# A change to a kernel

A Trainium2 kernel in raw Bass. Each change is traced through the code before it is run; then its result is given, and at the end why.

## The inputs

From the reference program:

~~~python
kernel_name = 'mk_decoder_preln_d1_seqx_r8_6e700e'
~~~

The reference program's inputs, by name, type and shape:

~~~text
x: float32 [2, 512, 128]
ctx_768: float32 [2, 77, 96]
L0_attn_W_qkv: float32 [384, 128]
L0_attn_W_o: float32 [128, 128]
L0_xattn_Wq: float32 [128, 128]
L0_xattn_bq: float32 [128]
L0_xattn_Wk: float32 [96, 128]
L0_xattn_bk: float32 [128]
L0_xattn_Wv: float32 [96, 128]
L0_xattn_bv: float32 [128]
L0_xattn_W1: float32 [128, 256]
L0_xattn_b1: float32 [256]
L0_xattn_W2: float32 [256, 128]
L0_xattn_b2: float32 [128]
L0_ffn_gate_w: float32 [128, 8]
L0_ffn_w1: float32 [8, 128, 512]
L0_ffn_w2: float32 [8, 512, 128]
~~~

## The kernel

This version passes the check below. Parts that the changes do not touch are left out, as marked.

~~~python
from contextlib import ExitStack
import numpy as np
import concourse.bass as bass
from concourse import mybir
F32 = mybir.dt.float32
BF16 = mybir.dt.bfloat16
F32R = mybir.dt.float32r
ALU = mybir.AluOpType
ACT = mybir.ActivationFunctionType
AX = mybir.AxisListType
P = 128
B, S, C, H = 2, 512, 128, 16
HD = C // H
NT = S // P
M, CT = 77, 96
MP = 80
E, CAP, FF = 8, 2 * S // 8, 512
NC = FF // P
G = 4
NG = H // G
SCALE = float(np.float32(HD ** -0.5))
EPS = 1e-5
PARTS = 3
SLOT_ROWS = PARTS * PARTS * HD
ALIBI = SLOT_ROWS
MAXROW = 96
ROWS = MAXROW + 2
VW = 32
def max_units(kind):
    if kind == "cross":
        return [(t, tuple(range(G)), M) for t in range(NT)]
    return ([(3, (h,), 4 * P) for h in range(G)] + [(2, (h,), 3 * P) for h in range(G)]
            + [(1, (0, 1), 2 * P), (1, (2, 3), 2 * P), (0, (0, 1, 2, 3), P)])
def exp_units(kind):
    if kind == "cross":
        return [(S * h, S, [(h, 0, 0, 0)]) for h in range(G)]
    units = []
    for a in (0, 2):
        for h in (a, a + 1):
            units.append((2 * S * h, S, [(h, 0, 0, 0)]))
            units.append((2 * S * h + S, S, [(h, 1, 0, 1), (h, 3, 3 * P, 3)]))
        units.append((2 * S * G + S * (a // 2), S, [(a, 2, 0, 2), (a + 1, 2, 2 * P, 2)]))
    return units
WEIGHT = {"score_slot": 0.85, "cross_slot": 0.85, "max": 0.6, "negmax": 1.0, "values": 0.9, "values_out": 0.6,
# ... lines 45 to 48 left out
VALUE_SLOTS = (2, 3, 5, 6, 7, 8, 9)
NEGROW_DELAY = 3
LEAD_UNITS = 6
def together(streams, requires, bank_users):
    clocks, places, order, done = [0.0] * len(streams), [0] * len(streams), [], {}
    holder = None
    while True:
        choice = None
        for i, stream in enumerate(streams):
            if places[i] == len(stream):
                continue
            entry = stream[places[i]][1]
            needs = requires.get(entry, [])
            if any(need not in done for need in needs):
                continue
            if holder and holder[0] != i and entry and entry[0] in bank_users["all"]:
                continue
            at = max([clocks[i]] + [done[need] for need in needs])
            if choice is None or at < choice[0]:
                choice = (at, i)
        if choice is None:
            break
        at, i = choice
        weight, entry = streams[i][places[i]]
        places[i] += 1
        clocks[i] = at + weight
        if entry:
            order.append(entry)
            done[entry] = clocks[i]
            if holder and holder[0] == i and entry[0] == holder[1]:
                holder = None
            if entry[0] in bank_users["held"]:
                holder = (i, bank_users["held"][entry[0]])
    assert all(p == len(stream) for p, stream in zip(places, streams))
    return order
def schedule():
    def weigh(*entries):
        return [(WEIGHT[entry[0]], entry) for entry in entries]
    def maxima(n):
        return weigh(*[("max", n, i) for i in range(len(max_units(KIND(n))))])
    def finish(n):
        return weigh(*[("values", n, j) for j in range(NT if KIND(n) == "self" else 1)], ("values_out", n)) \
            + [(WEIGHT["pause"], None)] + weigh(("output", n))
    def step(n, ahead=(), lead=0):
        entries = []
        add = entries.append
        slot = WEIGHT["score_slot" if KIND(n) == "self" else "cross_slot"]
        exp = [("scores", n, i) for i in range(len(exp_units(KIND(n))))]
        mx = [("max", m, i) for m in ahead for i in range(len(max_units(KIND(m))))][lead:]
        n_slots = max(len(exp), len(mx))
        chunks = [entry for _, entry in finish(n - 1)] if n not in FIRST else []
        for i in range(n_slots):
            if i < len(exp):
                add((slot, exp[i]))
            for _ in range(-(-len(mx) // (n_slots - i))):
                add((0 if i < len(exp) else slot, mx.pop(0)))
                m, last = entries[-1][1][1:]
                if last == len(max_units(KIND(m))) - 1:
                    add((0, ("negmax", m)))
                    pending.append([m, NEGROW_DELAY if KIND(n) == "self" else 1])
            if pending:
                pending[0][1] -= 1
                if pending[0][1] < 0:
                    add((0, ("negrow", pending.pop(0)[0])))
            if chunks and (i in VALUE_SLOTS if n_slots > 6 else i >= 1):
                add((0, chunks.pop(0)))
        entries.extend((slot / 2, c) for c in chunks)
        return entries
    def tail(b):
        return weigh(("onT", b), ("residual", b), ("sum", b), ("norm", b), ("xnT", 1, b), ("q2", b), ("q2parts", b),
                     ("q2read", b))
    def mlp(b):
        return weigh(("onT", B + b), ("hidden", b, 0), ("hidden", b, 1), ("mlp", b), ("sum", B + b),
                     ("norm", B + b), ("xnT", 2, b), ("gate", b), ("probs", b), ("choice", b))
    def selection(b):
        return weigh(*[("top", b, r) for r in range(ROUNDS)], ("slots", b), ("slotsT", b))
    def experts(b):
        first, last = b * E, (b + 1) * E
        entries = [("choose", first), ("gather", first), ("turn", first), ("choose", first + 1)]
        for k in range(first, last):
            entries.append(("experts_hidden", k))
            if k + 1 < last:
                entries.append(("gather", k + 1))
            if k + 2 < last:
                entries.append(("choose", k + 2))
            entries.append(("experts_out", k))
            if k > first:
                entries.append(("combine", k - 1))
            if k + 1 < last:
                entries.append(("turn", k + 1))
        entries += [("combine", last - 1), ("combined", b)]
        return [(WEIGHT["expert"], entry) for entry in entries]
    def beginning(n):
        return maxima(n) + weigh(("negmax", n)) + [(0, ("negrow", n))]
    pending = []
    attention = maxima(0) + weigh(("negmax", 0)) + maxima(1)[0:LEAD_UNITS]
    attention.insert(3 - LEAD_UNITS, (0, ("negrow", 0)))
    attention += step(0, [1, 2], LEAD_UNITS) + weigh(("context_keys",))
    for n in range(1, 2 * NG - 2):
        attention += step(n, [n + 2])
    attention += step(6) + step(7, [8, 9]) + step(8, [10]) + step(9, [11]) + step(10) + step(11) + finish(11)
    attention += beginning(12) + beginning(13) + step(12, [14]) + step(13, [15]) + step(14) + step(15) + finish(15)
    chains = [tail(b) + mlp(b) + selection(b) + weigh(("finish", b)) for b in range(B)]
    requires = {("onT", 0): [("output", 3)], ("onT", 1): [("output", 7)], ("max", 8, 0): [("q2read", 0)],
                ("max", 12, 0): [("q2read", 1)], ("onT", 2): [("output", 11), ("q2parts", 1)],
                ("onT", 3): [("output", 15), ("choice", 0)], ("weights", 0): [("output", 7)],
                ("choose", 0): [("slotsT", 0)], ("choose", E): [("slotsT", 1)],
                ("finish", 0): [("combined", 0)], ("finish", 1): [("combined", 1)],
                ("experts_hidden", 0): [("weights", 3)]}
    bank_users = {"held": {"residual": "sum", "mlp": "sum", "q2": "q2parts"},
                  "all": ("onT", "residual", "xnT", "q2", "hidden", "mlp", "gate", "choice", "slotsT", "finish")}
    return together([attention + experts(0) + experts(1)] + chains + [weigh(*[("weights", i) for i in range(4)])],
                    requires, bank_users)
GROUPS = [("self", b, g) for b in range(B) for g in range(NG)] + [("cross", b, g) for b in range(B) for g in range(NG)]
NGR = len(GROUPS)
ROUNDS = CAP // 8
FIRST = (0, 12)
def KIND(n):
    return GROUPS[n][0]
MX_FIRST, ST_FIRST = [0], [0]
for _kind, _, _ in GROUPS:
    MX_FIRST.append(MX_FIRST[-1] + len(max_units(_kind)))
    ST_FIRST.append(ST_FIRST[-1] + len(exp_units(_kind)))
def play(handlers):
    for what, *args in schedule():
        if what in handlers:
            handlers[what](*args)
def split(engine, link, parts, value, rest):
    link(engine.tensor_copy(parts[:, 0], value))
    link(engine.tensor_tensor(rest, value, parts[:, 0], ALU.subtract))
    link(engine.tensor_copy(parts[:, 1], rest))
    return engine.tensor_tensor(parts[:, 2], rest, parts[:, 1], ALU.subtract)
def decoder_block(nc, x, first, ctxw, late, rows, k_fixed, q_fixed, k2_fixed, mw1, mw2, out):
    MXB, STB = 3, 2
    ctx = ExitStack()
    with ctx:
        def sb(name, shape, dt=F32):
            return ctx.enter_context(nc.sbuf_tensor(name, shape, dt))
        def sem(name):
            return ctx.enter_context(nc.semaphore(name))
        def cut(tile, *widths):
            at, res = 0, []
            for w in widths:
                res.append(tile[:, at:at + w])
                at += w
            return res
        ps = [ctx.enter_context(nc.psum_tensor(f"bank{i}", [P, 512], F32)) for i in range(8)]
        mx_banks = [ps[2], ps[3], ps[7]]
        st_banks = [ps[4], ps[5]]
        pv_bank, tp_bank, tail_bank = ps[0], ps[1], ps[6]
        gather_banks, hid_banks, turn_bank, y_bank, comb_bank = [ps[2], ps[3]], [ps[5], ps[1]], ps[4], ps[7], ps[0]
        x_sb = sb("x_sb", [P, B, NT, C])
        xn = sb("xn", [P, B, NT, C])
        xnT = sb("xnT", [P, B, S])
        stats = sb("stats", [P, NT, 6])
        mv = sb("mv", [P, B * NT, 2])
# ... lines 205 to 225 left out
        V2s = sb("V2s", [M, B, H, VW])
        prob = [sb(f"prob{i}", [P, 5 * 2 * S]) for i in range(2)]
        nmax = [sb(f"nmax{i}", [P, NT, G]) for i in range(2)]
        nmp = [sb(f"nmp{i}", [P, NT, 2, G], BF16) for i in range(2)]
# ... lines 230 to 232 left out
        on = [sb(f"on{b}", [P, NT, C]) for b in range(B)]
        onT = [sb(f"onT{b}", [P, S]) for b in range(B)]
        mw1_sb = Ks[0][:].rearrange("p h s -> p (h s)").bitcast(F32).rearrange("p (e f) -> p e f", e=E)
        mw2_sb = Ks[1][:].rearrange("p h s -> p (h s)").bitcast(F32).rearrange("p (e c n) -> p e c n", e=E, c=NC)
        q32 = [Qs[b][:].rearrange("p h s -> p (h s)").bitcast(F32) for b in range(B)]
        h1 = [q32[b][:, 0:2 * S].rearrange("p (j s) -> p j s", j=2) for b in range(B)]
        work, sel, slot = ([q32[b][0:E, i * S:(i + 1) * S] for b in range(B)] for i in (2, 3, 4))
        ones = sb("ones", [E, S])
        top8 = sb("top8", [E, 8])
        gmax = sb("gmax", [P, NT])
        gsum = sb("gsum", [P, NT])
        pr = [sb(f"pr{b}", [P, NT, E]) for b in range(B)]
        pr_rest = sb("pr_rest", [P, NT, E])
        prs = [sb(f"prs{b}", [P, PARTS, NT, E], BF16) for b in range(B)]
        xns = [sb(f"xns{b}", [P, PARTS, NT, C], BF16) for b in range(B)]
        onehot = [sb(f"onehot{i}", [P, NT, CAP], BF16) for i in range(2)]
        scatter = [sb(f"scatter{i}", [P, S], F32R) for i in range(2)]
        ys = [sb(f"ys{i}", [P, 2, C], F32R) for i in range(2)]
        slT = [sb(f"slT{b}", [P, NT, E]) for b in range(B)]
        pslot = [sb(f"pslot{i}", [P, 1]) for i in range(2)]
        combT = [oT[b] for b in range(B)]
        hidden = [prob[0][:, i * S:(i + 1) * S] for i in range(2)]
        xin = [prob[1][:, i * CAP:(i + 1) * CAP] for i in range(2)]
        q_scr = [nc.dram_tensor(f"q_scr{i}", (PARTS, HD * H, S), BF16, kind="Internal").ap() for i in range(2 * B)]
        k_scr = [nc.dram_tensor(f"k_scr{b}", (PARTS, HD * H, S), BF16, kind="Internal").ap() for b in range(B)]
        k2_scr = nc.dram_tensor("k2_scr", (PARTS, HD * H, B * MP), BF16, kind="Internal").ap()
        s_x = [sem(f"s_x{b}") for b in range(B)]
        s_first = sem("s_first")
        s_ctxw = sem("s_ctxw")
        s_late = sem("s_late")
        s_moew = sem("s_moew")
        s_const = sem("s_const")
        s_fixed = [sem(f"s_fixed{b}") for b in range(B)]
        s_fixed2 = sem("s_fixed2")
        s_vpad = sem("s_vpad")
        s_dve = sem("s_dve")
        s_pool = sem("s_pool")
        s_identb = sem("s_identb")
        s_var = sem("s_var")
        s_rstd = sem("s_rstd")
        s_xn = sem("s_xn")
        s_centred = sem("s_centred")
# ... lines 275 to 321 left out
        s_slT = sem("s_slT")
        s_onehot = sem("s_onehot")
        s_gather = sem("s_gather")
        s_xin = sem("s_xin")
        s_pslot = sem("s_pslot")
        s_turn = sem("s_turn")
        s_scatter = sem("s_scatter")
        s_hid = sem("s_hid")
        s_gelu = sem("s_gelu")
        s_yp = sem("s_yp")
        s_yhi = sem("s_yhi")
        s_y = sem("s_y")
# ... lines 334 to 341 left out
        def _(sp):
            ROWS_OF_PART = PARTS * HD
            HALF = H // 2
            def write_q(i):
                sp.wait_ge(s_qparts, i + 1)
                sp.dma_start(q_scr[i].rearrange("p c s -> c p s"), qparts[i % 2][:]).then_inc(s_qscr, 16)
            def read_q(i, b):
                sp.wait_ge(s_qscr, 16 * (i + 1))
                if i >= B:
                    sp.wait_ge(s_st, ST_FIRST[NG * (b + 1)])
                for half in range(2):
                    for p in range(PARTS):
                        src = q_scr[i][p].rearrange("(d h) s -> d h s", d=HD)[:, HALF * half:HALF * (half + 1)]
                        src = src.rearrange("d h s -> d (h s)").unsqueeze(0).to_broadcast([PARTS, HD, HALF * S])
                        dst = Qs[b][ROWS_OF_PART * p:ROWS_OF_PART * (p + 1), HALF * half:HALF * (half + 1)]
                        sp.dma_start(dst.rearrange("p h s -> p (h s)"), src).then_inc(s_qstack[i][half], 16)
            def write_k(i, scr, width):
                sp.wait_ge(s_kparts[i], 1)
                sp.dma_start(scr.rearrange("p c s -> c p s"), kparts[i % 2][:, :, 0:width]).then_inc(s_kscr, 16)
            def read_k(i, tile, scr):
                sp.wait_ge(s_kscr, 16 * (i + 1))
                src = scr.rearrange("p (d h) s -> (p d) h s", d=HD)
                for half in range(2):
                    heads = slice(HALF * half, HALF * (half + 1))
                    for r in range(PARTS):
                        sp.dma_start(tile[ROWS_OF_PART * r:ROWS_OF_PART * (r + 1), heads], src[:, heads])\
                            .then_inc(s_kstack[i][half], 16)
# ... lines 369 to 386 left out
            read_k(1, Ks[1], k_scr[1])
            def negmax(n):
                kind, b, g = GROUPS[n]
                sp.wait_ge(s_nmT, n + 1)
                sp.dma_start(Qs[b][MAXROW:ROWS, G * g:G * g + G], nmT[n % 2][:]).then_inc(s_nmrow[n % 2], 16)
            def context_keys():
                sp.dma_start(K2s[SLOT_ROWS:ROWS], k2_fixed).then_inc(s_fixed2, 16)
                write_k(2, k2_scr, B * MP)
                read_k(2, K2s, k2_scr)
            def weights(i):
                if i == 0:
                    sp.wait_ge(s_st, ST_FIRST[B * NG])
                tile, src = ((mw1_sb, mw1), (mw2_sb, mw2))[i // 2]
                half = slice(i % 2 * (E // 2), (i % 2 + 1) * (E // 2))
                sp.dma_start(tile[:, half], src[:, half]).then_inc(s_moew, 16)
            def finish(b):
                sp.wait_ge(s_fin, b + 1)
                sp.dma_start(out.rearrange("b (t p) c -> p b t c", p=P)[:, b], x_sb[:, b]).then_inc(s_out, 16)
# ... lines 405 to 409 left out
        def _(pool):
            links = 0
            def link(ins):
                nonlocal links
                links += 1
                ins.then_inc(s_pool, 1)
                pool.wait_ge(s_pool, links)
            def rstd_of(n, b):
                pool.wait_ge(s_var, n + 1)
                pool.tensor_tensor(rstd[:, NT * b:NT * b + NT], veps[:, NT * b:NT * b + NT], neghalf[:],
                                   ALU.pow).then_inc(s_rstd, 1)
            link(pool.memset(neghalf[:], -0.5))
            pool.memset(V2s[:], 0.0).then_inc(s_vpad, 1)
            pool.memset(Vs[0][:], 0.0).then_inc(s_vpad, 1)
            rstd_of(0, 0)
            link(pool.memset(maskb[:], 0.0))
            pool.affine_select(out=maskb[:], in_=maskb[:], compare_op=ALU.is_ge, fill=-1e30, base=0,
                               pattern=[[-1, P]], channel_multiplier=1).then_inc(s_const, 1)
            pool.wait_ge(s_vpad, 2)
            pool.memset(V2s[:, :, :, HD:HD + 1], 1.0).then_inc(s_vpad, 1)
            pool.memset(Vs[0][:, :, :, HD:HD + 1], 1.0).then_inc(s_vpad, 1)
            rstd_of(1, 1)
            pool.memset(Vs[1][:], 0.0).then_inc(s_vpad, 1)
            pool.wait_ge(s_vpad, 5)
            pool.memset(Vs[1][:, :, :, HD:HD + 1], 1.0).then_inc(s_vpad, 1)
            for i, width in ((1, S), (2, B * MP)):
                pool.wait_ge(s_kfull, i + 1)
                if i == 2:
                    pool.wait_ge(s_kscr, 16)
                split(pool, link, kparts[i % 2][:, :, 0:width], full[2][:, 0:width], rest[2][:, 0:width])\
                    .then_inc(s_kparts[i], 1)
                pool.wait_ge(s_kparts[i], 1)
            link(pool.memset(ones[:], 1.0))
            def scores(n, i):
                if KIND(n) == "cross":
                    return
                at, width, blocks = exp_units("self")[i]
                pool.wait_ge(s_exp, ST_FIRST[n] + i + 1)
                nb = len(blocks)
                if nb == 1:
                    v = prob[n % 2][:, at:at + P].unsqueeze(1)
                else:
                    step = blocks[1][2]
                    v = prob[n % 2][:, at:at + S].rearrange("p (n s) -> p n s", s=P)[:, 0:step // P + 1:step // P, :]
                pool.affine_select(out=v, in_=v, compare_op=ALU.is_ge, fill=0.0, base=0,
                                   pattern=[[0, nb], [1, P]], channel_multiplier=-1).then_inc(s_causal, 1)
            def reciprocal_deviation(i):
                b = i % B
                rstd_of(B + i, b)
                if i < B:
                    if i == 0:
                        pool.wait_ge(s_late, 32)
                    pool.wait_ge(s_centred, i + 1)
                    pool.tensor_tensor(x_sb[:, b], x_sb[:, b], b2_sb.unsqueeze(1).to_broadcast([P, NT, C]), ALU.add)\
                        .then_inc(s_b2, 1)
            def split_tokens(ln, b):
                if ln == 2:
                    pool.wait_ge(s_norm, B + b + 1)
                    split(pool, link, xns[b], xn[:, b], rest[2][:].rearrange("p (t c) -> p t c", t=NT))\
                        .then_inc(s_xns, 1)
            def split_probs(b):
                pool.wait_ge(s_pr, b + 1)
                split(pool, link, prs[b], pr[b][:], pr_rest[:]).then_inc(s_prs, 1)
            play({"scores": scores, "xnT": split_tokens, "choice": split_probs,
                  "norm": reciprocal_deviation})
        @block.scalar
        def _(act):
            def copy_xnT(i, b, bank):
                act.wait_ge(s_xnTp, i + 1)
                act.copy(xnT[:, b], bank[:]).then_inc(s_xnT, 1)
            def copy_values(b):
                act.wait_ge(s_vp, b + 1)
                act.wait_ge(s_vpad, 4 + 2 * b)
                act.copy(Vs[b][:, :, :, 0:HD], v_banks[b][:].rearrange("p (t h d) -> p t h d", t=NT, d=HD))\
                    .then_inc(s_v, 1)
            def scale_queries(b):
                act.wait_ge(s_qp, b + 1)
                act.activation(full[3 * b][:], q_banks[b][:], ACT.Copy, scale=SCALE).then_inc(s_qfull, 1)
            def copy_keys(i, width):
                act.wait_ge(s_kp, i + 1)
                if i == 2:
                    act.wait_ge(s_kparts[1], 1)
                if i < B:
                    act.copy(full[1 + i][:, 0:width], k_banks[i][:, 0:width]).then_inc(s_kfull, 1)
                else:
                    act.activation(full[2][:, 0:width], k_banks[i][:, 0:width], ACT.Identity, bias=bk_sb[:, 0:1])\
                        .then_inc(s_kfull, 1)
# ... lines 497 to 502 left out
            for b in range(B):
                act.copy(V2s[:, b, :, 0:HD], v_banks[2][0:M, b * C:(b + 1) * C].rearrange("p (h d) -> p h d", d=HD))\
                    .then_inc(s_v, 1)
            act.wait_ge(s_late, 32)
            copy_keys(2, B * MP)
            def negmax_out(n):
                act.wait_ge(s_nmTp, n + 1)
                if n >= 2:
                    act.wait_ge(s_nmrow[n % 2], 16 * (n // 2))
                act.copy(nmT[n % 2][:], tp_bank[:].bitcast(BF16)[0:2 * G, 0:S]).then_inc(s_nmT, 1)
            def scores(n, i):
                rows = P if KIND(n) == "self" else M
                at, width, blocks = exp_units(KIND(n))[i]
                seq = ST_FIRST[n] + i
                act.wait_ge(s_st, seq + 1)
                if n >= 2:
                    act.wait_ge(s_pv, n - 1)
                act.activation(prob[n % 2][0:rows, at:at + width], st_banks[seq % STB][0:rows, 0:width],
                               ACT.Exp).then_inc(s_exp, 1)
            def values_out(n):
                act.wait_ge(s_pv, n + 1)
                if n >= 2:
                    act.wait_ge(s_oTp, n - 1)
                act.copy(oT[n % 2][:], pv_bank[:]).then_inc(s_oT, 1)
            def scale_tokens(i):
                b = i % B
                act.wait_ge(s_centred, i + 1)
                act.wait_ge(s_rstd, B + i + 1)
                for t in range(NT):
                    ins = act.activation(xn[:, b, t], xn[:, b, t], ACT.Copy, scale=rstd[:, NT * b + t:NT * b + t + 1])
                ins.then_inc(s_norm, 1)
            def hidden_mlp(b, j):
                act.wait_ge(s_h1p, 2 * b + j + 1)
                act.activation(h1[b][:, j], tail_bank[:], ACT.Relu, bias=b1_sb[:, j:j + 1]).then_inc(s_h1, 1)
            def gate(b):
                act.wait_ge(s_gz, b + 1)
                act.activation(pr[b][:], pr[b][:], ACT.Exp).then_inc(s_gexp, 1)
            def turn(k):
                act.wait_ge(s_turn, k + 1)
                if k >= 2:
                    act.wait_ge(s_comb, k - 1)
                act.copy(scatter[k % 2][:], turn_bank[:].bitcast(BF16)[:, 0:S]).then_inc(s_scatter, 1)
            def experts_hidden(k):
                act.wait_ge(s_hid, k + 1)
                if k >= 2:
                    act.wait_ge(s_yp, k - 1)
                act.activation(hidden[k % 2], hid_banks[k % 2][:], ACT.Gelu).then_inc(s_gelu, 1)
            def experts_out(k):
                act.wait_ge(s_yp, k + 1)
                act.wait_ge(s_pslot, k + 1)
                if k >= 2:
                    act.wait_ge(s_comb, k - 1)
                act.activation(ys[k % 2][:, 0], y_bank[:, 0:C], ACT.Copy, scale=pslot[k % 2][:, 0:1])\
                    .then_inc(s_yhi, 1)
            def gathered(b):
                act.wait_ge(s_comb, E * (b + 1))
                act.copy(combT[b][:], comb_bank[:]).then_inc(s_combT, 1)
            play({"negrow": negmax_out, "norm": scale_tokens, "combined": gathered, "scores": scores, "values_out": values_out,
                  "xnT": lambda ln, b: copy_xnT(B * ln + b, b, tail_bank), "hidden": hidden_mlp, "gate": gate,
                  "turn": turn, "experts_hidden": experts_hidden, "experts_out": experts_out})
        @block.vector
        def _(dve):
            links = 0
            def link(ins):
                nonlocal links
                links += 1
                ins.then_inc(s_dve, 1)
                dve.wait_ge(s_dve, links)
            def statistics(b):
                for t in range(NT):
                    ins = dve.bn_stats(stats[:, t], x_sb[:, b, t])
                link(ins)
                for t in range(NT):
                    ins = dve.bn_aggr(mv[:, NT * b + t], stats[:, t])
                link(ins)
                dve.tensor_scalar(veps[:, NT * b:NT * b + NT], mv[:, NT * b:NT * b + NT, 1], EPS, None, ALU.add)\
                    .then_inc(s_var, 1)
            def normalise_tokens(n, b):
                dve.wait_ge(s_rstd, n + 1)
                for t in range(NT):
                    i = NT * b + t
                    ins = dve.tensor_scalar(xn[:, b, t], x_sb[:, b, t], mv[:, i, 0:1], rstd[:, i:i + 1],
                                            ALU.subtract, ALU.mult)
                ins.then_inc(s_xn, 1)
                dve.wait_ge(s_xn, n + 1)
            def split_queries(i, value):
                if i >= B:
                    dve.wait_ge(s_qscr, 16 * (i - 1))
                split(dve, link, qparts[i % 2], value, rest[0][:]).then_inc(s_qparts, 1)
            def cross_queries(b):
                dve.wait_ge(s_qp, B + b + 1)
                dve.tensor_scalar(full[0][:], tail_bank[:], bq_sb[:, 0:1], SCALE, ALU.add, ALU.mult)\
                    .then_inc(s_q2full, 1)
                dve.wait_ge(s_q2full, b + 1)
                split_queries(B + b, full[0][:])
# ... lines 598 to 615 left out
            def maxima(n, i):
                t, heads, keys = max_units(KIND(n))[i]
                seq = MX_FIRST[n] + i
                dve.wait_ge(s_mx, seq + 1)
                bank = mx_banks[seq % MXB][:, 0:len(heads) * keys].rearrange("p (h k) -> p h k", k=keys)
                dve.tensor_reduce(nmax[n % 2][:, t, heads[0]:heads[0] + len(heads)], bank, AX.X, ALU.max,
                                  negate=True).then_inc(s_mxfree, 1)
            def negmax(n):
                dve.wait_ge(s_mxfree, MX_FIRST[n + 1])
                if n >= 2:
                    dve.wait_ge(s_nmTp, n - 1)
                link(dve.tensor_copy(nmp[n % 2][:, :, 0, :], nmax[n % 2][:]))
                dve.tensor_tensor(nmp[n % 2][:, :, 1, :], nmax[n % 2][:], nmp[n % 2][:, :, 0, :], ALU.subtract)\
                    .then_inc(s_nmp, 1)
            def output(n):
                kind, b, g = GROUPS[n]
                dve.wait_ge(s_oTp, n + 1)
                tp = tp_bank[:].rearrange("p (t h w) -> p t h w", t=NT, w=VW)
                link(dve.reciprocal(rden[:], tp[:, :, :, HD]))
                w = G * HD
                o = on[b][:, :, w * g:w * g + w].rearrange("p t (h d) -> p t h d", d=HD)
                dve.tensor_tensor(o, tp[:, :, :, 0:HD], rden[:].unsqueeze(3).to_broadcast([P, NT, G, HD]),
                                  ALU.mult).then_inc(s_on, 1)
                dve.wait_ge(s_on, n + 1)
            def copy_onT(i):
                dve.wait_ge(s_onTp, i + 1)
                dve.tensor_copy(onT[i % B][:], tail_bank[:]).then_inc(s_onT, 1)
            def add_residual(i, b):
                dve.wait_ge(s_resp, i + 1)
                if i >= B:
                    dve.wait_ge(s_b2, i - B + 1)
                xb = x_sb[:, b].rearrange("p t c -> p (t c)")
                dve.tensor_tensor(xb, tail_bank[:], xb, ALU.add).then_inc(s_res, 1)
                dve.wait_ge(s_res, i + 1)
                statistics(b)
                for t in range(NT):
                    ins = dve.tensor_scalar(xn[:, b, t], x_sb[:, b, t], mv[:, NT * b + t, 0:1], None, ALU.subtract)
                ins.then_inc(s_centred, 1)
            def gate(b):
                dve.wait_ge(s_gate, b + 1)
                z = tail_bank[:, 0:NT * E].rearrange("p (n e) -> p n e", e=E)
                link(dve.tensor_reduce(gmax[:], z, AX.X, ALU.max))
                dve.tensor_tensor(pr[b][:], z, gmax[:].unsqueeze(2).to_broadcast([P, NT, E]), ALU.subtract)\
                    .then_inc(s_gz, 1)
            def probs(b):
                dve.wait_ge(s_gexp, b + 1)
                link(dve.tensor_reduce(gsum[:], pr[b][:], AX.X, ALU.add))
                link(dve.reciprocal(gsum[:], gsum[:]))
                dve.tensor_tensor(pr[b][:], pr[b][:], gsum[:].unsqueeze(2).to_broadcast([P, NT, E]), ALU.mult)\
                    .then_inc(s_pr, 1)
                dve.wait_ge(s_pr, b + 1)
            def choice(b):
                dve.wait_ge(s_prT, b + 1)
                dve.tensor_copy(work[b], tail_bank[0:E, :]).then_inc(s_work, 1)
                dve.wait_ge(s_work, b + 1)
            def top(b, r):
                link(dve.max(top8[:], work[b]))
                link(dve.match_replace(work[b], top8[:], work[b], -1.0))
            def slots(b):
                link(dve.tensor_scalar(sel[b], work[b], 0.0, None, ALU.is_lt))
                link(dve.tensor_tensor_scan(slot[b], sel[b], ones[:], 0.0, ALU.add, ALU.mult))
                dve.tensor_tensor(slot[b], slot[b], sel[b], ALU.mult).then_inc(s_slot, 1)
            def slotsT(b):
                dve.wait_ge(s_slotT, b + 1)
                dve.tensor_copy(slT[b][:], tail_bank[:, 0:NT * E].rearrange("p (t n) -> p t n", t=NT)).then_inc(s_slT, 1)
                dve.wait_ge(s_slT, b + 1)
            def choose(k):
                b, e = divmod(k, E)
                if k >= 2:
                    dve.wait_ge(s_turn, k - 1)
                dve.tensor_tensor(onehot[k % 2][:], iota_sb.unsqueeze(1).to_broadcast([P, NT, CAP]),
                                  slT[b][:, :, e:e + 1].to_broadcast([P, NT, CAP]), ALU.is_equal)\
                    .then_inc(s_onehot, 1)
            def gather(k):
                dve.wait_ge(s_gather, k + 1)
                if k >= 2:
                    dve.wait_ge(s_hid, k - 1)
                bank = gather_banks[k % 2]
                dve.tensor_copy(xin[k % 2], bank[:, 0:CAP]).then_inc(s_xin, 1)
                if k >= 2:
                    dve.wait_ge(s_y, k - 1)
                dve.tensor_reduce(pslot[k % 2][:], bank[:, CAP:CAP + PARTS], AX.X, ALU.add).then_inc(s_pslot, 1)
            def experts_out(k):
                dve.wait_ge(s_yhi, k + 1)
                dve.wait_ge(s_pslot, k + 1)
                dve.scalar_tensor_tensor(ys[k % 2][:, 1], y_bank[:, 0:C], pslot[k % 2][:, 0:1], ys[k % 2][:, 0],
                                         ALU.mult, ALU.subtract).then_inc(s_y, 1)
            def finish(b):
                dve.wait_ge(s_combTp, b + 1)
                xb = x_sb[:, b].rearrange("p t c -> p (t c)")
                dve.tensor_tensor(xb, tail_bank[:], xb, ALU.add).then_inc(s_fin, 1)
            play({"max": maxima, "negmax": negmax, "output": output, "onT": copy_onT,
                  "sum": lambda i: add_residual(i, i % B),
                  "q2parts": cross_queries,
                  "gate": gate, "probs": probs,
                  "choice": choice, "top": top, "slots": slots, "slotsT": slotsT, "choose": choose,
                  "gather": gather, "experts_out": experts_out, "finish": finish})
        @block.tensor
        def _(pe):
            def transposed(bank, tiles):
                for t in range(NT):
                    src = tiles(t)
                    ins = pe.transpose(bank[0:src.shape[1], t * P:t * P + P], src, ident_sb)
                return ins
            pe.wait_ge(s_first, 16)
            for b in range(B):
                pe.wait_ge(s_xn, b + 1)
                transposed(ps[2 + b], lambda t: xn[:, b, t]).then_inc(s_xnTp, 1)
                pe.wait_ge(s_xnT, b + 1)
                pe.matmul(k_banks[b][:], wqkvT_sb[:, C:2 * C], xnT[:, b], start=True, stop=True).then_inc(s_kp, 1)
                pe.matmul(q_banks[b][:], wqkvT_sb[:, 0:C], xnT[:, b], start=True, stop=True).then_inc(s_qp, 1)
                for t in range(NT):
                    ins = pe.matmul(v_banks[b][:, t * C:(t + 1) * C], xnT[:, b, t * P:(t + 1) * P],
                                    wqkvT_sb[:, 2 * C:3 * C], start=True, stop=True)
                ins.then_inc(s_vp, 1)
# ... lines 731 to 744 left out
            def operands(n):
                kind, b, g = GROUPS[n]
                if kind == "self":
                    return Qs[b][0:ROWS, G * g:G * g + G], Ks[b][0:ROWS, G * g:G * g + G]
                return Qs[b][0:ROWS, G * g:G * g + G], K2s[0:ROWS, G * g:G * g + G, MP * b:MP * b + M]
            def max_scores(n, i):
                kind, b, g = GROUPS[n]
# ... lines 752 to 763 left out
                if seq >= MXB:
                    pe.wait_ge(s_mxfree, seq - MXB + 1)
                bank = mx_banks[seq % MXB]
                for j, h in enumerate(heads):
                    ins = pe.matmul(bank[:, j * keys:(j + 1) * keys], q[0:MAXROW, h, t * P:(t + 1) * P],
# ... lines 769 to 773 left out
                ins.then_inc(s_mx, 1)
            def negmax(n):
                pe.wait_ge(s_nmp, n + 1)
                take("outputs", (s_nmT, n + 1))
                for t in range(NT):
                    ins = pe.transpose(tp_bank[:].bitcast(BF16)[0:2 * G, t * P:(t + 1) * P],
                                       nmp[n % 2][:, t].rearrange("p i h -> p (i h)"), identb[:])
                ins.then_inc(s_nmTp, 1)
            def scores(n, i):
                kind, b, g = GROUPS[n]
                q, k = operands(n)
# ... lines 785 to 815 left out
            users = {}
            def take(bank, user):
                if bank in users:
                    pe.wait_ge(*users[bank])
                users[bank] = user
            def output(n):
                pe.wait_ge(s_oT, n + 1)
                take("outputs", (s_on, n + 1))
                transposed(tp_bank, lambda t: oT[n % 2][:, t * P:(t + 1) * P]).then_inc(s_oTp, 1)
            def turn_on(i):
                pe.wait_ge(s_on, NG * (i + 1))
                take("tail", (s_onT, i + 1))
                transposed(tail_bank, lambda t: on[i % B][:, t]).then_inc(s_onTp, 1)
            def residual(b):
                pe.wait_ge(s_late, 32)
                pe.wait_ge(s_onT, b + 1)
                take("tail", (s_res, b + 1))
                for t in range(NT):
                    ins = pe.matmul(tail_bank[:, t * C:(t + 1) * C], onT[b][:, t * P:(t + 1) * P], woT_sb, start=True,
                                    stop=True)
                ins.then_inc(s_resp, 1)
            def turn_xn(ln, b):
                i = B * ln + b
                pe.wait_ge(s_norm, i - B + 1)
                take("tail", (s_xnT, i + 1))
                transposed(tail_bank, lambda t: xn[:, b, t]).then_inc(s_xnTp, 1)
            def q2(b):
                pe.wait_ge(s_xnT, B + b + 1)
                take("tail", (s_q2full, b + 1))
                pe.matmul(tail_bank[:], wq_sb, xnT[:, b], start=True, stop=True).then_inc(s_qp, 1)
            def hidden_mlp(b, j):
                pe.wait_ge(s_onT, B + b + 1)
                take("tail", (s_h1, 2 * b + j + 1))
                pe.matmul(tail_bank[:], w1_sb[:, j * C:(j + 1) * C], onT[b][:], start=True, stop=True).then_inc(s_h1p, 1)
            def mlp(b):
                pe.wait_ge(s_h1, 2 * b + 2)
                take("tail", (s_res, B + b + 1))
                for t in range(NT):
                    for j in range(2):
                        ins = pe.matmul(tail_bank[:, t * C:(t + 1) * C], h1[b][:, j, t * P:(t + 1) * P],
                                        w2_sb[:, j * C:(j + 1) * C], start=(j == 0), stop=(j == 1),
                                        skip_group_check=True)
                ins.then_inc(s_resp, 1)
            def gate(b):
                pe.wait_ge(s_xnT, 2 * B + b + 1)
                take("tail", (s_gz, b + 1))
                for t in range(NT):
                    ins = pe.matmul(tail_bank[:, t * E:(t + 1) * E], xnT[:, b, t * P:(t + 1) * P], gw_sb, start=True,
                                    stop=True)
                ins.then_inc(s_gate, 1)
            def choice(b):
                pe.wait_ge(s_pr, b + 1)
                take("tail", (s_work, b + 1))
                transposed(tail_bank, lambda t: pr[b][:, t]).then_inc(s_prT, 1)
            def slots(b):
                pe.wait_ge(s_slot, b + 1)
                take("tail", (s_slT, b + 1))
                for t in range(NT):
                    ins = pe.transpose(tail_bank[:, t * E:(t + 1) * E], slot[b][:, t * P:(t + 1) * P],
                                       ident_sb[0:E, 0:E])
                ins.then_inc(s_slotT, 1)
            def gather(k):
                b, e = divmod(k, E)
                pe.wait_ge(s_onehot, k + 1)
                pe.wait_ge(s_xns, b + 1)
                pe.wait_ge(s_prs, b + 1)
                if k >= 2:
                    pe.wait_ge(s_pslot, k - 1)
                bank = gather_banks[k % 2]
                for t in range(NT):
                    for i in range(PARTS):
                        pe.matmul(bank[:, 0:CAP], xns[b][:, i, t], onehot[k % 2][:, t], start=(t == 0 and i == 0),
                                  stop=(t == NT - 1 and i == PARTS - 1), skip_group_check=True)
                for t in range(NT):
                    ins = pe.matmul(bank[:, CAP:CAP + PARTS], onehot[k % 2][:, t], prs[b][:, :, t, e],
                                    start=(t == 0), stop=(t == NT - 1), skip_group_check=True)
                ins.then_inc(s_gather, 1)
            def turn(k):
                if k >= 1:
                    pe.wait_ge(s_scatter, k)
                for t in range(NT):
                    ins = pe.transpose(turn_bank[:].bitcast(BF16)[:, t * P:(t + 1) * P], onehot[k % 2][:, t],
                                       identb[:])
                ins.then_inc(s_turn, 1)
            def experts_hidden(k):
                b, e = divmod(k, E)
                if k == 0:
                    pe.wait_ge(s_moew, 64)
                pe.wait_ge(s_xin, k + 1)
                if k >= 2:
                    pe.wait_ge(s_gelu, k - 1)
                for c in range(NC):
                    ins = pe.matmul(hid_banks[k % 2][:, c * CAP:(c + 1) * CAP], mw1_sb[:, e, c * P:(c + 1) * P],
                                    xin[k % 2], start=(c == 0), stop=True, skip_group_check=True)
                ins.then_inc(s_hid, 1)
            def experts_out(k):
                b, e = divmod(k, E)
                pe.wait_ge(s_gelu, k + 1)
                if k >= 1:
                    pe.wait_ge(s_y, k)
                for c in range(NC):
                    ins = pe.matmul(y_bank[:, 0:C], hidden[k % 2][:, c * CAP:(c + 1) * CAP], mw2_sb[:, e, c],
                                    start=(c == 0), stop=(c == NC - 1))
                ins.then_inc(s_yp, 1)
            def combine(k):
                b, e = divmod(k, E)
                pe.wait_ge(s_y, k + 1)
                pe.wait_ge(s_scatter, k + 1)
                if e == 0 and b:
                    pe.wait_ge(s_combT, b)
                for i in range(2):
                    ins = pe.matmul(comb_bank[:], ys[k % 2][:, i], scatter[k % 2][:], start=(e == 0 and i == 0),
                                    stop=(e == E - 1 and i == 1))
                ins.then_inc(s_comb, 1)
            def finish(b):
                pe.wait_ge(s_combT, b + 1)
                take("tail", (s_fin, b + 1))
                transposed(tail_bank, lambda t: combT[b][:, t * P:(t + 1) * P]).then_inc(s_combTp, 1)
            play({"finish": finish, "max": max_scores, "negrow": negmax, "scores": scores, "values": values, "output": output,
                  "onT": turn_on, "residual": residual, "xnT": turn_xn, "q2": q2, "hidden": hidden_mlp, "mlp": mlp,
                  "gate": gate, "choice": choice, "slotsT": slots, "gather": gather, "turn": turn, "experts_hidden": experts_hidden,
                  "experts_out": experts_out, "combine": combine})
def bf16_parts(v):
    out = []
    for _ in range(PARTS):
        hi = (v.view(np.uint32) & np.uint32(0xFFFF0000)).view(np.float32)
        out.append((hi.view(np.uint32) >> 16).astype(np.uint16))
        v = (v - hi).astype(np.float32)
    return np.stack(out)
def fixed_rows(rows, width):
    out = np.zeros((ROWS - SLOT_ROWS, H, width), np.uint16)
    for row, bits in rows:
        out[row - SLOT_ROWS] = bits
    return out
def shape_constants():
    slopes = np.float32([(2.0 ** -0.5) ** (i + 1) for i in range(H)])
    alibi = bf16_parts(np.ascontiguousarray(-(slopes[:, None] * np.arange(S, dtype=np.float32)[None, :])))
    one = np.uint16(0x3F80)
    return {
        "k_fixed": fixed_rows([(ALIBI + i, alibi[i]) for i in range(PARTS)] + [(MAXROW, one), (MAXROW + 1, one)], S),
        "q_fixed": fixed_rows([(ALIBI + i, one) for i in range(PARTS)], S),
        "k2_fixed": fixed_rows([(MAXROW, one), (MAXROW + 1, one)], B * MP),
    }
def kernel(x, ctx_768, L0_attn_W_qkv, L0_attn_W_o, L0_xattn_Wq, L0_xattn_bq, L0_xattn_Wk, L0_xattn_bk,
# ... lines 960 to 964 left out
    def channel_first(w):
        return w.reshape(w.shape[0], H, HD).transpose(0, 2, 1).reshape(w.shape[0], C)
    wqkvT = a(L0_attn_W_qkv).T
    padded = np.zeros((CT, B, MP), np.float32)
# ... lines 969 to 987 left out
    for name, v in data.items():
        v = np.ascontiguousarray(v)
        arrays[f"in_{name}"] = v
        t = nc.dram_tensor(f"in_{name}", v.shape, mybir.dt.from_np(v.dtype), kind="ExternalInput").ap()
        args[name] = t.bitcast(BF16) if v.dtype == np.uint16 else t
    out = nc.dram_tensor("out", (B, S, C), F32, kind="ExternalOutput").ap()
# ... lines 994 to 997 left out
~~~

## The check

Each version is built for the chip and then run in the instruction-level simulator with its race detector on. The run must end, and the outputs must be finite and agree with the reference within bounds. A version can fail by a data race, a semaphore race, a deadlock, NaN or inf, wrong values, a read of memory that it has not written, or a refusal by the build. The simulator fills memory that was never written with NaN and refuses most reads of bytes that still belong to an earlier tile.

## Change 1, to the kernel above

~~~diff
--- before.py
+++ after.py
@@ -146,23 +146,28 @@
     attention += step(0, [1, 2], LEAD_UNITS) + weigh(("context_keys",))
     for n in range(1, 2 * NG - 2):
         attention += step(n, [n + 2])
-    attention += step(6) + step(7, [8, 9]) + step(8, [10]) + step(9, [11]) + step(10) + step(11) + finish(11)
-    attention += beginning(12) + beginning(13) + step(12, [14]) + step(13, [15]) + step(14) + step(15) + finish(15)
+    attention += step(6) + step(7) + finish(7)
+    for n in (8, 12):
+        attention += step(n, [n + 2]) + step(n + 1, [n + 3]) + step(n + 2) + step(n + 3) + finish(n + 3)
     chains = [tail(b) + mlp(b) + selection(b) + weigh(("finish", b)) for b in range(B)]
-    requires = {("onT", 0): [("output", 3)], ("onT", 1): [("output", 7)], ("max", 8, 0): [("q2read", 0)],
-                ("max", 12, 0): [("q2read", 1)], ("onT", 2): [("output", 11), ("q2parts", 1)],
+    requires = {("onT", 0): [("output", 3)], ("onT", 1): [("output", 7)], ("max", 8, 0): [("q2read", 0), ("negmax", 7)],
+                ("max", 12, 0): [("q2read", 1), ("negmax", 11)], ("onT", 2): [("output", 11), ("q2parts", 1)],
                 ("onT", 3): [("output", 15), ("choice", 0)], ("weights", 0): [("output", 7)],
                 ("choose", 0): [("slotsT", 0)], ("choose", E): [("slotsT", 1)],
                 ("finish", 0): [("combined", 0)], ("finish", 1): [("combined", 1)],
                 ("experts_hidden", 0): [("weights", 3)]}
+    for n in (8, 12):
+        requires[("scores", n, 0)] = [("negrow", n), ("negmax", n + 1)]
+        requires[("scores", n + 1, 0)] = [("negrow", n + 1)]
     bank_users = {"held": {"residual": "sum", "mlp": "sum", "q2": "q2parts"},
                   "all": ("onT", "residual", "xnT", "q2", "hidden", "mlp", "gate", "choice", "slotsT", "finish")}
-    return together([attention + experts(0) + experts(1)] + chains + [weigh(*[("weights", i) for i in range(4)])],
+    return together([attention + experts(0) + experts(1)] + chains + [weigh(*[("weights", i) for i in range(4)])]
+                    + [beginning(n) + beginning(n + 1) for n in (8, 12)],
                     requires, bank_users)
 GROUPS = [("self", b, g) for b in range(B) for g in range(NG)] + [("cross", b, g) for b in range(B) for g in range(NG)]
 NGR = len(GROUPS)
 ROUNDS = CAP // 8
-FIRST = (0, 12)
+FIRST = (0, 8, 12)
 def KIND(n):
     return GROUPS[n][0]
 MX_FIRST, ST_FIRST = [0], [0]
@@ -253,6 +258,7 @@
         combT = [oT[b] for b in range(B)]
         hidden = [prob[0][:, i * S:(i + 1) * S] for i in range(2)]
         xin = [prob[1][:, i * CAP:(i + 1) * CAP] for i in range(2)]
+        yf = [prob[1][:, 2 * CAP + i * C:2 * CAP + (i + 1) * C] for i in range(2)]
         q_scr = [nc.dram_tensor(f"q_scr{i}", (PARTS, HD * H, S), BF16, kind="Internal").ap() for i in range(2 * B)]
         k_scr = [nc.dram_tensor(f"k_scr{b}", (PARTS, HD * H, S), BF16, kind="Internal").ap() for b in range(B)]
         k2_scr = nc.dram_tensor("k2_scr", (PARTS, HD * H, B * MP), BF16, kind="Internal").ap()
@@ -470,7 +476,10 @@
             def split_probs(b):
                 pool.wait_ge(s_pr, b + 1)
                 split(pool, link, prs[b], pr[b][:], pr_rest[:]).then_inc(s_prs, 1)
-            play({"scores": scores, "xnT": split_tokens, "choice": split_probs,
+            def experts_out(k):
+                pool.wait_ge(s_yhi, k + 1)
+                pool.tensor_tensor(ys[k % 2][:, 1], yf[k % 2], ys[k % 2][:, 0], ALU.subtract).then_inc(s_y, 1)
+            play({"experts_out": experts_out, "scores": scores, "xnT": split_tokens, "choice": split_probs,
                   "norm": reciprocal_deviation})
         @block.scalar
         def _(act):
@@ -537,6 +546,11 @@
             def gate(b):
                 act.wait_ge(s_gz, b + 1)
                 act.activation(pr[b][:], pr[b][:], ACT.Exp).then_inc(s_gexp, 1)
+            def gather(k):
+                act.wait_ge(s_gather, k + 1)
+                if k >= 2:
+                    act.wait_ge(s_hid, k - 1)
+                act.copy(xin[k % 2], gather_banks[k % 2][:, 0:CAP]).then_inc(s_xin, 1)
             def turn(k):
                 act.wait_ge(s_turn, k + 1)
                 if k >= 2:
@@ -552,6 +566,7 @@
                 act.wait_ge(s_pslot, k + 1)
                 if k >= 2:
                     act.wait_ge(s_comb, k - 1)
+                act.activation(yf[k % 2], y_bank[:, 0:C], ACT.Copy, scale=pslot[k % 2][:, 0:1])
                 act.activation(ys[k % 2][:, 0], y_bank[:, 0:C], ACT.Copy, scale=pslot[k % 2][:, 0:1])\
                     .then_inc(s_yhi, 1)
             def gathered(b):
@@ -559,7 +574,7 @@
                 act.copy(combT[b][:], comb_bank[:]).then_inc(s_combT, 1)
             play({"negrow": negmax_out, "norm": scale_tokens, "combined": gathered, "scores": scores, "values_out": values_out,
                   "xnT": lambda ln, b: copy_xnT(B * ln + b, b, tail_bank), "hidden": hidden_mlp, "gate": gate,
-                  "turn": turn, "experts_hidden": experts_hidden, "experts_out": experts_out})
+                  "gather": gather, "turn": turn, "experts_hidden": experts_hidden, "experts_out": experts_out})
         @block.vector
         def _(dve):
             links = 0
@@ -681,25 +696,19 @@
                 dve.wait_ge(s_slT, b + 1)
             def choose(k):
                 b, e = divmod(k, E)
+                if e == 0:
+                    dve.wait_ge(s_slT, b + 1)
                 if k >= 2:
                     dve.wait_ge(s_turn, k - 1)
                 dve.tensor_tensor(onehot[k % 2][:], iota_sb.unsqueeze(1).to_broadcast([P, NT, CAP]),
                                   slT[b][:, :, e:e + 1].to_broadcast([P, NT, CAP]), ALU.is_equal)\
                     .then_inc(s_onehot, 1)
             def gather(k):
-                dve.wait_ge(s_gather, k + 1)
-                if k >= 2:
-                    dve.wait_ge(s_hid, k - 1)
+                dve.wait_ge(s_xin, k + 1)
                 bank = gather_banks[k % 2]
-                dve.tensor_copy(xin[k % 2], bank[:, 0:CAP]).then_inc(s_xin, 1)
                 if k >= 2:
                     dve.wait_ge(s_y, k - 1)
                 dve.tensor_reduce(pslot[k % 2][:], bank[:, CAP:CAP + PARTS], AX.X, ALU.add).then_inc(s_pslot, 1)
-            def experts_out(k):
-                dve.wait_ge(s_yhi, k + 1)
-                dve.wait_ge(s_pslot, k + 1)
-                dve.scalar_tensor_tensor(ys[k % 2][:, 1], y_bank[:, 0:C], pslot[k % 2][:, 0:1], ys[k % 2][:, 0],
-                                         ALU.mult, ALU.subtract).then_inc(s_y, 1)
             def finish(b):
                 dve.wait_ge(s_combTp, b + 1)
                 xb = x_sb[:, b].rearrange("p t c -> p (t c)")
@@ -708,8 +717,7 @@
                   "sum": lambda i: add_residual(i, i % B),
                   "q2parts": cross_queries,
                   "gate": gate, "probs": probs,
-                  "choice": choice, "top": top, "slots": slots, "slotsT": slotsT, "choose": choose,
-                  "gather": gather, "experts_out": experts_out, "finish": finish})
+                  "choice": choice, "top": top, "slots": slots, "slotsT": slotsT, "choose": choose, "gather": gather, "finish": finish})
         @block.tensor
         def _(pe):
             def transposed(bank, tiles):
@@ -881,6 +889,7 @@
                 pe.wait_ge(s_prs, b + 1)
                 if k >= 2:
                     pe.wait_ge(s_pslot, k - 1)
+                    pe.wait_ge(s_xin, k - 1)
                 bank = gather_banks[k % 2]
                 for t in range(NT):
                     for i in range(PARTS):
@@ -912,7 +921,7 @@
                 b, e = divmod(k, E)
                 pe.wait_ge(s_gelu, k + 1)
                 if k >= 1:
-                    pe.wait_ge(s_y, k)
+                    pe.wait_ge(s_yhi, k)
                 for c in range(NC):
                     ins = pe.matmul(y_bank[:, 0:C], hidden[k % 2][:, c * CAP:(c + 1) * CAP], mw2_sb[:, e, c],
                                     start=(c == 0), stop=(c == NC - 1))
~~~

### Trace

**1. Hunks in order.**
- `schedule()`: `finish(7)` follows `step(7)`. Groups 8, 9, 12, 13 get their maxima, negmax and negrow from two new streams, with new `requires`. `FIRST` gains 8.
- `yf[i]`: columns 256:384 and 384:512 of `prob[1]`.
- Pool gains `experts_out`: reads `yf`, `ys[:,0]`; writes `ys[:,1]`; increments `s_y`.
- ACT gains `gather` (`xin`, `s_xin`) and an activation into `yf`.
- DVE: `choose` waits on `s_slT`; `gather` keeps only the `pslot` reduce, after `s_xin`; `experts_out` goes.
- PE: `gather` also waits `s_xin >= k-1`; `experts_out` waits `s_yhi >= k` instead of `s_y`.

**2. Is every entry still issued once?** Maxima 0 and 1 come from the prefix, with 1 and 2 completed in step 0. Steps 1 to 5 add 3 to 7. The new streams give 8, 9 and 12, 13; steps 8, 9, 12, 13 give 10, 11, 14, 15. Finishes: 7 and 11 and 15 are explicit. Steps 8 and 12 are in `FIRST`, so they do not repeat 7 or 11; steps 9 to 11 and 13 to 15 carry their predecessors. Each occurs once.

**3. Is the order of maxima kept?** Bank and count both come from `seq = MX_FIRST[n] + i`, so n must rise. `("max", 8, 0)` requires negmax 7. Maxima 10 sit after scores(8,0), which requires negmax 9. Maxima 12 require negmax 11, and maxima 14 sit after scores(12,0), which requires negmax 13. The sequence is strictly 7, 8, 9, 10 up to 15.

**4. Can negrow 8 overtake negrow 7?** No `requires` forbids it, and the count on `s_nmTp` would then be wrong. Step 5 has 11 slots (11 max units, 10 exp units); negmax 7 comes at i=10 with delay 3, which drops to 2. Step 6 takes it to 1, 0, -1, so negrow 7 follows scores(6,2), about 3 x 0.85 = 2.55 after negmax 7. The new stream starts no earlier than negmax 7 and spends 4 x 0.6 + 1.0 = 3.4 before negrow 8. Negrow 7 is chosen first. Negmax 8 may precede negrow 7, but it waits `s_nmTp >= 7`, met by negrow 6 in step 5. Negmax 9, at 5.8, waits for 8, which negrow 7 supplies.

**5. The same at 11 and 12.** Step 9 has four slots, negmax 11 at i=3, delay 1 down to 0. The left-over chunk `output(8)` costs 0.425, then scores(10,0) costs 0.85, so negrow 11 stands at 1.275. Negrow 12 stands at 3.4 or later. Negrow 10 is in step 9 behind scores(9,0), which requires negrow 9; negrow 14 is behind scores(13,0), which requires negrow 13. Sound.

**6. Does `together` stall?** `q2read 0` needs output 3; `q2read 1` needs output 7, which no longer depends on group 8. `onT 2` needs output 11 and q2parts 1, both reachable. Beginning streams use no tail-bank entries, so the holder does not stop them. The final assertion holds. All engines play one order, and the waits met so far name earlier entries.

**7. Buffers shared by the earlier groups.** `nmax[0]` of group 8 is overwritten only after negmax 6 and 7 on DVE; group 10 follows negmax 8. `nmp[0]` for 12 waits `s_nmTp >= 11`. `nmT[0]` for 12 waits `s_nmrow[0] >= 96`: negrows 0, 2, 4, 6, 8, 10 make six DMAs of 16, and each waits for the one before, so no two increments compete. Negrow 12 writes `Qs[1]` rows 96:98; `q2read 1` precedes it, and `read_q` waits `ST_FIRST[8]`, after the self scores that read those rows. `h1[b]` over `Qs[b]` still needs output 11 or 15. `on[0]` is rewritten by output 8, behind `onT 0` on PE, whose matmuls complete in order.

**8. Left-out lines.** Parts of `max_scores`, `scores` and `values` are not printed; whether they consult `FIRST` or the old order cannot be read, and nothing is concluded from them.

**9. `xin` on ACT.** k=0: ACT waits `s_gather >= 1`, copies `ps[2]`. k=2: also `s_hid >= 1`, so `experts_hidden(0)` has finished reading `xin[0]`. k=15: `s_hid >= 14`, the hidden pass of k=13. PE reads after `s_xin >= k+1`. DVE reduces only after `s_xin >= k+1`, so ACT and DVE never read one bank together, the collision the Trainium skill's PSUM page warns of. PE refills at k=2 after `s_pslot >= 1` and `s_xin >= 1`: both readers of k=0 are done.

**10. Does moving `s_xin` off DVE lose an implied order?** `hid_banks[1]` is `ps[1]`, which DVE's `output(15)` read. `experts_hidden(1)` waits `s_xin >= 2`; ACT raised that after `s_gather >= 2`, PE after `s_onehot >= 2`, which DVE raises past `output(15)`, where it waited `s_on`. The same chain covers DVE's maxima reads of `ps[2]`, `ps[3]`, `ps[7]`. `ps[5]` was last read by ACT, before its own gather.

**11. `yf`.** First write at k=0 follows `s_yp >= 1`; PE had issued and completed `values(15)` earlier, so `prob[1]` is free. Columns 256:512 miss `xin` at 0:256. The first activation has no increment; the second, behind it on ACT, carries `s_yhi`. The Trainium skill's PSUM page calls ACT's queue strict FIFO and ties updates to instruction completion, and `scale_tokens` likewise signals only on its last write. Rewrite at k=2: `act.wait_ge(s_comb, 1)` stands above both activations; combine(0) waited `s_y >= 1`, Pool's read of k=0. At k=15, `s_comb >= 14` covers k=13.

**12. Pool operands and values.** All three are SBUF, [128,128], fp32 or F32R; the sources are PSUM only on ACT, so the ban on Pool touching PSUM is kept. The result is y·pslot rounded to fp32, minus the F32R part, equivalent within bounds to the removed DVE form. Output in F32R was already what DVE wrote; that Pool may write it is not stated by the Trainium skill, a small residue.

**13. Release of `y_bank` and `pslot`.** PE `experts_out(1)` waits `s_yhi >= 1`: both ACT reads of `ps[7]` are over and DVE no longer reads it. `pslot[0]` at k=2 waits `s_y >= 1`, after Pool waited `s_yhi >= 1`, after ACT's scale reads. The removed DVE wait on `s_hid` guarded only the removed copy.

**14. Cycle check, middle trip k=5.** Order: hidden 5, gather 6, choose 7, out 5, combine 4, turn 6. DVE gather 6 needs `s_xin` 7 and `s_y` 5 (out 4); ACT gather 6 needs `s_gather` 7 and `s_hid` 5; PE gather 6 needs `s_pslot` 5. ACT out 5 needs `s_comb` 4, combine 3 of the trip before. All point backwards, and at k=15 no later gather exists.

**15. Weighing.** No fault emerged. The riskiest access is the unsignalled write of `yf` read by Pool, closed by `pool.wait_ge(s_yhi, k + 1)` and, for reuse, `act.wait_ge(s_comb, k - 1)`. The negrow order rests on weights, but holds numerically. The forecast is that the version passes, with the unseen PE lines as main doubt.

Verdict before the run: it passes the check (chance of passing: 85 in 100).

### Result

The version passed the check.

## Why change 1 passed

A near version failed with a data race:

~~~text
PsumBankConflict: PSUM bank conflict (core 0): Activation READ(bank2) and the earlier DVE READ(bank2) both use PSUM bank 2, partitions 0-31, and nothing orders them: the earlier instruction is DVE instruction #345 and engine Activation is only synchronized with DVE instructions through #344.
Prior Instruction I-1821 : DVE TensorReduce wait:S[s_gather]>=1 out=[dt.float32@pslot0_set:[[1, 128], [1, 1]]] in=[dt.float32@bank2_set+128:[[512, 128], [1, 3]]] op=AluOpType.add axis=AxisListType.X  update:S[s_pslot]++1
Current Instruction I-929 : ACT TensorCopy wait:S[s_gather]>=1 out=[dt.float32@prob1_set:[[5120, 128], [1, 128]]] in=[dt.float32@bank2_set:[[512, 128], [1, 128]]]  update:S[s_xin]++1
~~~

From that version to this one:

~~~diff
--- before.py
+++ after.py
@@ -705,5 +705,5 @@
                     .then_inc(s_onehot, 1)
             def gather(k):
-                dve.wait_ge(s_gather, k + 1)
+                dve.wait_ge(s_xin, k + 1)
                 bank = gather_banks[k % 2]
                 if k >= 2:
~~~

The easiest place to break was the split of `gather`. ACT now copies `gather_banks[k % 2][:, 0:CAP]`, while DVE still reduces `bank[:, CAP:CAP + PARTS]` of the same PSUM bank. The columns are disjoint, but that does not help. The message reports two reads of bank 2, partitions 0-31, that nothing orders, and the PSUM page likewise counts reads against reads from two engines on one bank × quadrant as a collision.

In the near version neither engine waited for the other's read of the bank. For k=0 both waited only on `s_gather`: the message prints `wait:S[s_gather]>=1` on the DVE TensorReduce I-1821 and on the ACT TensorCopy I-929, so PE's increment released both.

The passing version puts `dve.wait_ge(s_xin, k + 1)` before the reduce. ACT's copy carries `.then_inc(s_xin, 1)`, so the copy is complete before DVE reads. DVE still follows PE's fill, because ACT waited `s_gather >= k + 1` before the copy.

The way back is closed too. PE refills the bank for k=2 after `s_pslot >= 1` and `s_xin >= 1`, so ACT's next copy from that bank follows DVE's reduce. The diff between the two versions is that one wait.

The trace in hindsight. The forecast was right. Step 9 decided it: it named the ACT/DVE bank collision and closed it with `s_xin >= k+1`, the line the near version lacks. The recounts hold: negrow 7 at 2.55 against 3.4 for negrow 8, negrow 11 at 1.275, and `s_nmrow[0] >= 96` from six DMAs.

The pass settles for the checker the doubts of step 8 (left-out parts of `max_scores`, `scores`, `values`) and step 12 (Pool writing F32R). Step 11 rests the unsignalled `yf` write on ACT's strict FIFO and on the second activation's completion. The checker accepts that; on the chip it is not run.

To carry over. When one engine's two reads of a PSUM bank are split between ACT and VectorE, check that one read waits for the other's completion and not only for the matmul that filled the bank, even where the columns are disjoint.
